# A change to a kernel

A Trainium2 kernel in Tile for eight cores. Each change is traced through the code before it is run; then its result is given, and at the end why.

## The inputs

From the reference program:

~~~python
kernel_name = 'mk_decoder_preln_d1_seqx_r4_385c3f'
~~~

The reference program's inputs, by name, type and shape, before any split over the cores:

~~~text
x: bfloat16 [8, 256, 512]
ctx_2048: bfloat16 [8, 256, 512]
L0_attn_Wq: bfloat16 [512, 512]
L0_attn_bq: bfloat16 [512]
L0_attn_Wk: bfloat16 [512, 512]
L0_attn_bk: bfloat16 [512]
L0_attn_Wv: bfloat16 [512, 512]
L0_attn_bv: bfloat16 [512]
L0_attn_Wo: bfloat16 [512, 512]
L0_attn_bo: bfloat16 [512]
L0_xattn_ssm_kernel: bfloat16 [32, 512]
L0_xattn_D: bfloat16 [32]
L0_ffn_w_router: bfloat16 [8, 512]
L0_ffn_w1: bfloat16 [8, 352, 512]
L0_ffn_w2: bfloat16 [8, 512, 352]
L0_ffn_w3: bfloat16 [8, 352, 512]
~~~

## The kernel

This version passes the check below.

~~~python
import math
import ml_dtypes
import numpy as np
import concourse.bass as bass
from concourse import mybir
BF = mybir.dt.bfloat16
F32 = mybir.dt.float32
ALU = mybir.AluOpType
ACT = mybir.ActivationFunctionType
AX = mybir.AxisListType
H, D, E = 16, 32, 512
NX, FE = 8, 352
OFF = [0, 8, 15, 21, 26, 30, 33, 35, 36]
def input_shard_spec():
    batch = (("core_a", "core_b", "hbm"), None, None)
    return {"x": batch, "ctx_2048": batch}
def _slopes():
    start = 2 ** (-(2 ** -(math.log2(H) - 3)))
    return [start * start**i for i in range(H)]
def _aug_rows():
    bf = ml_dtypes.bfloat16
    a = np.zeros((128, 4, 2, 128), np.float32)
    sl = np.asarray(_slopes(), np.float32)
    for g in range(4):
        for c in range(4):
            a[32 * g + c, c] = 1.0
            a[32 * g + 4 + c, c] = 1.0
            rest = (sl[4 * c + g] * np.arange(256, dtype=np.float32)).reshape(2, 128)
            for r in range(3):
                term = rest.astype(bf).astype(np.float32)
                a[32 * g + 8 + r, c] = term
                rest = rest - term
    return a.astype(bf)
def kernel(tc, ins, outs):
    nc = tc.nc
    out = outs[0]
    slopes = _slopes()
    from contextlib import ExitStack
    with ExitStack() as es:
        cst = es.enter_context(tc.tile_pool(name="cst", bufs=1))
        wts = es.enter_context(tc.tile_pool(name="wts", bufs=1))
        big = es.enter_context(tc.tile_pool(name="big", bufs=1))
        wk = es.enter_context(tc.tile_pool(name="wk", bufs=2))
        sm = es.enter_context(tc.tile_pool(name="sm", bufs=4))
        dr = es.enter_context(tc.tile_pool(name="dr", bufs=1, space=bass.MemoryType.DRAM))
        pp = es.enter_context(tc.tile_pool(name="pp", bufs=6, space=bass.MemoryType.PSUM))
        pa = es.enter_context(tc.tile_pool(name="pa", bufs=1, space=bass.MemoryType.PSUM))
        def ps(shape=(128, 512), dt=F32):
            return pp.tile(list(shape), dt, tag="ps", name="ps")
        xin = big.tile([128, 2, E], BF, name="xin", tag="xin")
        nc.sync.dma_start(out=xin[:], in_=ins["x"][0].rearrange("(t p) e -> p t e", p=128))
        xp = big.tile([128, 2, E], BF, name="xp")
        for t in range(2):
            nc.sync.dma_start(out=xp[:, t, :],
                              in_=ins["x"][0, t * 128 : (t + 1) * 128].rearrange("(h j) e -> j h e", j=8))
        kern = big.tile([32, 640], BF, name="kern")
        dcol = big.tile([32, 1], BF, name="dcol")
        nc.scalar.dma_start(out=kern[:, 128:640], in_=ins["L0_xattn_ssm_kernel"][:, :])
        nc.scalar.dma_start(out=dcol[:], in_=ins["L0_xattn_D"][:].rearrange("(h o) -> h o", o=1))
        nc.vector.memset(kern[:, 0:128], 0.0)
        nc.vector.tensor_add(kern[:, 128:129], kern[:, 128:129], dcol[:])
        kscr = dr.tile([32, 640], BF, name="kscr")
        nc.scalar.dma_start(out=kscr[:, :], in_=kern[:])
        aug_d = nc.inline_tensor(_aug_rows(), name="aug_rows")
        aug = cst.tile([128, 4, 2, 128], BF, name="aug")
        nc.scalar.dma_start(out=aug[:], in_=aug_d[:, :, :, :])
        bqk = cst.tile([128, 2, 4], BF, name="bqk")
        with nc.allow_non_contiguous_dma(reason="small bias columns"):
            nc.scalar.dma_start(out=bqk[:, 0, :], in_=ins["L0_attn_bq"][:].rearrange("(c p) -> p c", p=128))
            nc.scalar.dma_start(out=bqk[:, 1, :], in_=ins["L0_attn_bk"][:].rearrange("(c p) -> p c", p=128))
        bvb = cst.tile([128, E], BF, name="bvb")
        bob = cst.tile([128, E], BF, name="bob")
        nc.scalar.dma_start(out=bvb[:], in_=ins["L0_attn_bv"][:].partition_broadcast(128))
        nc.scalar.dma_start(out=bob[:], in_=ins["L0_attn_bo"][:].partition_broadcast(128))
        wrt = cst.tile([128, 4, NX], BF, name="wrt")
        with nc.allow_non_contiguous_dma(reason="small router"):
            for c in range(4):
                nc.scalar.dma_start(
                    out=wrt[:, c, :],
                    in_=ins["L0_ffn_w_router"][:, c * 128 : (c + 1) * 128].rearrange("e p -> p e"),
                )
        wqkvo = []
        for n in ("Wq", "Wk", "Wv"):
            w = wts.tile([128, 4, E], BF, name=n)
            nc.sync.dma_start_transpose(out=w[:], in_=ins["L0_attn_" + n][:, :])
            wqkvo.append(w)
        wq, wkk, wv = wqkvo
        ctxT = big.tile([128, 4, 256], BF, name="ctxT")
        nc.sync.dma_start_transpose(out=ctxT[:], in_=ins["ctx_2048"][0])
        wo = wts.tile([128, 4, E], BF, name="wo")
        nc.sync.dma_start_transpose(out=wo[:], in_=ins["L0_attn_Wo"][:, :])
        toep = big.tile([128, 32, 512], BF, name="toep", tag="toep")
        for h0 in range(0, 32, 4):
            src = kscr[h0 : h0 + 4, 1:513]
            src = bass.AP(tensor=src.tensor, offset=src.offset, ap=[[1, 128], [640, 4], [1, 512]])
            nc.gpsimd.dma_start(out=toep[:, h0 : h0 + 4, :], in_=src)
        ident = cst.tile([128, 128], BF, name="ident")
        nc.gpsimd.memset(ident[:], 1.0)
        nc.gpsimd.affine_select(out=ident[:], in_=ident[:], pattern=[[-1, 128]], compare_op=ALU.is_equal,
                                fill=0.0, base=0, channel_multiplier=1)
        flip = cst.tile([128, 128], BF, name="flip")
        nc.gpsimd.memset(flip[:], 1.0)
        nc.gpsimd.affine_select(out=flip[:], in_=flip[:], pattern=[[1, 128]], compare_op=ALU.is_equal,
                                fill=0.0, base=-127, channel_multiplier=1)
        cmask = cst.tile([128, 1, 128], BF, name="cmask")
        nc.gpsimd.memset(cmask[:], 0.0)
        nc.gpsimd.affine_select(out=cmask[:, 0, :], in_=cmask[:, 0, :], pattern=[[1, 128]], compare_op=ALU.is_ge,
                                fill=-1e30, base=0, channel_multiplier=-1)
        mhalf = cst.tile([128, 1], F32, name="mhalf")
        nc.gpsimd.memset(mhalf[:], -0.5)
        dist = cst.tile([128, 384], F32, name="dist")
        nc.gpsimd.iota(dist[:, 0:128], pattern=[[1, 128]], base=0, channel_multiplier=0,
                       allow_small_or_imprecise_dtypes=True)
        nc.gpsimd.iota(dist[:, 128:384], pattern=[[1, 256]], base=0, channel_multiplier=0,
                       allow_small_or_imprecise_dtypes=True)
        nc.gpsimd.affine_select(out=dist[:, 0:128], in_=dist[:, 0:128], pattern=[[-1, 128]], compare_op=ALU.is_ge,
                                fill=-1e30, base=0, channel_multiplier=1)
        nc.gpsimd.affine_select(out=dist[:, 128:384], in_=dist[:, 128:384], pattern=[[-1, 256]], compare_op=ALU.is_ge,
                                fill=-1e30, base=128, channel_multiplier=1)
        bias = cst.tile([128, H, 384], F32, name="bias")
        for h in range(H):
            nc.vector.tensor_scalar(bias[:, h, :], dist[:], float(slopes[h]), None, ALU.mult)
        def layernorm(src, dst):
            st = sm.tile([128, 6], F32, name="st", tag="st")
            mv = sm.tile([128, 2], F32, name="mv", tag="mv")
            ve = sm.tile([128, 1], F32, name="ve", tag="ve")
            rs = sm.tile([128, 1], F32, name="rs", tag="rs")
            nc.vector.bn_stats(st[:], src)
            nc.vector.bn_aggr(mv[:], st[:])
            nc.vector.tensor_scalar(ve[:], mv[:, 1:2], 1e-5, None, ALU.add)
            nc.gpsimd.tensor_tensor(rs[:], ve[:], mhalf[:], ALU.pow)
            nc.vector.tensor_scalar(dst, src, mv[:, 0:1], rs[:], ALU.subtract, ALU.mult)
        kT2 = big.tile([128, 4, 8, 32], BF, name="kT2", tag="kT2")
        for l2 in range(2):
            p = ps((128, 2, 32, 8))
            nc.tensor.matmul(p[:], lhsT=flip[:], rhs=ctxT[:, 2 * l2 : 2 * l2 + 2, :], start=True, stop=True)
            nc.scalar.copy(kT2[:, 2 * l2 : 2 * l2 + 2].rearrange("p l i h -> p l h i"), p[:])
        kv = big.tile([128, 4, 36, 32], BF, name="kv")
        for i in range(8):
            n = 8 - i
            nc.vector.tensor_tensor(
                kv[:, :, OFF[i] : OFF[i + 1], :],
                kT2[:, :, i:8, :],
                kT2[:, :, i : i + 1, :].to_broadcast([128, 4, n, 32]),
                ALU.mult,
            )
        y = big.tile([128, 4, 36, 32], BF, name="y")
        def conv_group(h0, nh, k):
            p = ps((128, 3, 4, 36))
            for hh in range(nh):
                h = h0 + hh
                for d in range(4):
                    nc.tensor.matmul(
                        p[:, hh, d:4, :],
                        lhsT=toep[:, h, d * 128 : (d + 1) * 128],
                        rhs=kv[:, 0 : 4 - d, :, h],
                        start=(d == 0),
                        stop=(d == 3),
                        skip_group_check=True,
                    )
            dst = y[:].rearrange("p l r h -> p h l r")[:, h0 : h0 + nh].rearrange("p h l r -> p h l r")
            if k % 2:
                nc.scalar.copy(dst, p[:, 0:nh])
            else:
                nc.vector.tensor_copy(dst, p[:, 0:nh])
        xb = big.tile([128, 2, E], F32, name="xb", tag="xb")
        xnT = big.tile([128, 4, 256], BF, name="xnT", tag="xnT")
        for t in range(2):
            xn = wk.tile([128, E], BF, name="xn", tag="lnout")
            layernorm(xin[:, t, :], xn[:])
            p = ps((128, 4, 128), BF)
            for c in range(4):
                nc.tensor.transpose(p[:, c, :], xn[:, c * 128 : (c + 1) * 128], ident[:])
            nc.scalar.copy(xnT[:, :, t * 128 : (t + 1) * 128], p[:])
        for t in range(2):
            nc.gpsimd.tensor_tensor(xb[:, t, :], xp[:, t, :], bob[:], ALU.add)
        qT = big.tile([128, 4, 256], BF, name="qT")
        kT = big.tile([128, 4, 256], BF, name="kT")
        bqkf = cst.tile([128, 2, 4], F32, name="bqkf")
        nc.vector.tensor_copy(bqkf[:], bqk[:])
        scale = 1.0 / math.sqrt(D)
        for w, dst, bi in ((wq, qT, 0), (wkk, kT, 1)):
            for c2 in range(2):
                p = ps((128, 2, 256))
                for cc in range(2):
                    c = 2 * c2 + cc
                    for k in range(4):
                        nc.tensor.matmul(p[:, cc, :], lhsT=w[:, k, c * 128 : (c + 1) * 128], rhs=xnT[:, k, :],
                                         start=(k == 0), stop=(k == 3), skip_group_check=True)
                for cc in range(2):
                    c = 2 * c2 + cc
                    nc.vector.tensor_scalar(dst[:, c, :], p[:, cc, :], bqkf[:, bi, c : c + 1],
                                            scale if bi == 0 else 1.0, ALU.add, ALU.mult)
        va = big.tile([128, 2, H, 33], BF, name="va")
        nc.gpsimd.memset(va[:, :, :, 32:33], 1.0)
        for t in range(2):
            p = ps()
            for k in range(4):
                nc.tensor.matmul(p[:], lhsT=xnT[:, k, t * 128 : (t + 1) * 128], rhs=wv[:, k, :],
                                 start=(k == 0), stop=(k == 3))
            nc.vector.tensor_tensor(va[:, t, :, 0:32], p[:].rearrange("p (h d) -> p h d", d=32),
                                    bvb[:].rearrange("p (h d) -> p h d", d=32), ALU.add)
        mneg = big.tile([128, 2, 4, 4], F32, name="mneg")
        mm = big.tile([128, 2, 4, 32], BF, name="mm")
        nc.gpsimd.memset(mm[:], 0.0)
        nc.gpsimd.memset(mm[:, :, :, 8:11], 1.0)
        mT = big.tile([128, 256], BF, name="mT")
        PT = big.tile([128, 3, 4, 4, 128], BF, name="PT")
        x1 = big.tile([128, 2, E], F32, name="x1")
        def attn_tile(t):
            nk = 128 * (t + 1)
            cs = 4 // (t + 1)
            for c0 in range(0, 4, cs):
                tiles = []
                for g in range(4):
                    p = ps((128, cs, nk))
                    tiles.append(p)
                for cc in range(cs):
                    for g in range(4):
                        r = slice(32 * g, 32 * g + 32)
                        nc.tensor.matmul(tiles[g][:, cc, :], lhsT=qT[r, c0 + cc, t * 128 : t * 128 + 128],
                                         rhs=kT[r, c0 + cc, 0:nk], start=True, stop=True, skip_group_check=True)
                for g in range(4):
                    for cc in range(cs):
                        c = c0 + cc
                        h = 4 * c + g
                        junk = wk.tile([128, 256], BF, name="junk")
                        nc.vector.tensor_tensor_reduce(
                            out=junk[:, 0:nk], in0=tiles[g][:, cc, :],
                            in1=bias[:, h, 0:128] if t == 0 else bias[:, h, 128:384],
                            scale=-1.0, scalar=3.0e38, op0=ALU.add, op1=ALU.min,
                            accum_out=mneg[:, t, g, c : c + 1])
            nc.vector.tensor_copy(mm[:, t, :, 0:4], mneg[:, t])
            nc.vector.tensor_tensor(mm[:, t, :, 4:8], mneg[:, t], mm[:, t, :, 0:4], ALU.subtract)
            p = ps((128, 128), BF)
            nc.tensor.transpose(p[:], mm[:, t].rearrange("p g r -> p (g r)"), ident[:])
            nc.vector.tensor_copy(mT[:, t * 128 : (t + 1) * 128], p[:])
            for kt in range(t + 1):
                slot = t + kt
                tiles = [ps((128, 4, 128)) for _ in range(4)]
                if kt == t:
                    for g in range(4):
                        nc.tensor.matmul(tiles[g][:], lhsT=ident[:], rhs=cmask[:].to_broadcast([128, 4, 128]),
                                         start=True, stop=False, skip_group_check=True)
                for c in range(4):
                    for g in range(4):
                        r = slice(32 * g, 32 * g + 32)
                        qs = slice(t * 128, t * 128 + 128)
                        nc.tensor.matmul(tiles[g][:, c, :], lhsT=kT[r, c, kt * 128 : kt * 128 + 128],
                                         rhs=qT[r, c, qs], start=(kt != t), stop=False, skip_group_check=True)
                        nc.tensor.matmul(tiles[g][:, c, :], lhsT=aug[r, c, kt, :],
                                         rhs=mT[r, qs], start=False, stop=True, skip_group_check=True)
                for g in range(4):
                    nc.scalar.activation(PT[:, slot, g], tiles[g][:], ACT.Exp)
            o = wk.tile([128, E], BF, name="o")
            for hb in range(2):
                p = ps((128, 8, 33))
                for hh in range(8):
                    h = 8 * hb + hh
                    c, g = h // 4, h % 4
                    for kt in range(t + 1):
                        nc.tensor.matmul(p[:, hh, :], lhsT=PT[:, t + kt, g, c, :], rhs=va[:, kt, h, :],
                                         start=(kt == 0), stop=(kt == t), skip_group_check=True)
                rc = sm.tile([128, 8, 1], F32, name="rc", tag="rc")
                nc.vector.reciprocal(rc[:], p[:, :, 32:33])
                nc.vector.tensor_tensor(o[:, hb * 256 : (hb + 1) * 256].rearrange("p (h d) -> p h d", d=32),
                                        p[:, :, 0:32], rc[:].to_broadcast([128, 8, 32]), ALU.mult)
            pT = ps((128, 4, 128), BF)
            for c in range(4):
                nc.tensor.transpose(pT[:, c, :], o[:, c * 128 : (c + 1) * 128], ident[:])
            oT = wk.tile([128, 4, 128], BF, name="oT")
            nc.scalar.copy(oT[:].rearrange("p c (j h) -> p c h j", j=8), pT[:].rearrange("p c (h j) -> p c h j", j=8))
            p = ps()
            for c in range(4):
                nc.tensor.matmul(p[:], lhsT=oT[:, c, :], rhs=wo[:, c, :], start=(c == 0), stop=(c == 3))
            nc.vector.tensor_tensor(x1[:, t, :], p[:], xb[:, t, :], ALU.add)
        attn_tile(0)
        attn_tile(1)
        k = 0
        for h0 in range(0, 32, 3):
            conv_group(h0, min(3, 32 - h0), k)
            k += 1
        w1T, w3T, w2T = [], [], []
        NW = 2 * 4 * FE + 3 * E
        wtail = big.tile([128, 3, NW], BF, name="wtail", tag="toep")
        for e in range(NX):
            if e < 5:
                wfull = wts.tile([128, NW], BF, name=f"wx{e}")[:]
            else:
                wfull = wtail[:, e - 5, :]
            t1 = wfull[:, 0 : 4 * FE].rearrange("p (k f) -> p k f", f=FE)
            t3 = wfull[:, 4 * FE : 8 * FE].rearrange("p (k f) -> p k f", f=FE)
            t2 = wfull[:, 8 * FE :].rearrange("p (k f) -> p k f", f=E)
            nc.sync.dma_start_transpose(out=t1[:], in_=ins["L0_ffn_w1"][e])
            nc.sync.dma_start_transpose(out=t3[:], in_=ins["L0_ffn_w3"][e])
            for j, f0 in enumerate((0, 128, 224)):
                nc.sync.dma_start_transpose(out=t2[:, j : j + 1, :], in_=ins["L0_ffn_w2"][e][:, f0 : f0 + 128])
            nc.gpsimd.memset(t2[0:32, 2, :], 0.0)
            w1T.append(t1)
            w3T.append(t3)
            w2T.append(t2)
        x2 = big.tile([128, 2, E], F32, name="x2", tag="xb")
        xn3T = big.tile([128, 4, 256], BF, name="xn3T", tag="xnT")
        cwB = big.tile([128, NX, 256], BF, name="cwB", tag="kT2")
        def xattn_tile(t):
            hs = slice(16 * t, 16 * t + 16)
            qn = wk.tile([128, E], BF, name="qn", tag="lnout")
            layernorm(x1[:, t, :], qn[:])
            p = ps((128, 4, 128), BF)
            for c in range(4):
                nc.tensor.transpose(p[:, c, :], qn[:, c * 128 : (c + 1) * 128], ident[:])
            q2 = wk.tile([128, 4, 8, 16], BF, name="q2")
            nc.scalar.copy(q2[:].rearrange("p l i h -> p l (i h)"), p[:])
            P = wk.tile([128, 4, 8, 8, 16], BF, name="P", bufs=1)
            for i in range(8):
                n = 8 - i
                nc.vector.tensor_tensor(P[:, :, i, i:8, :], y[:, :, OFF[i] : OFF[i + 1], hs],
                                        q2[:, :, i : i + 1, :].to_broadcast([128, 4, n, 16]), ALU.mult)
                if i < 7:
                    nc.vector.tensor_tensor(P[:, :, i + 1 : 8, i, :], y[:, :, OFF[i] + 1 : OFF[i + 1], hs],
                                            q2[:, :, i + 1 : 8, :], ALU.mult)
            pacc = ps()
            for l in range(4):
                for r in range(8):
                    nc.tensor.matmul(pacc[:, l * 128 : (l + 1) * 128], lhsT=P[:, l, r].rearrange("p j h -> p (j h)"),
                                     rhs=ident[:], start=(r == 0), stop=(r == 7), skip_group_check=True)
            nc.vector.tensor_tensor(x2[:, t, :], pacc[:], x1[:, t, :], ALU.add)
            xn3 = wk.tile([128, E], BF, name="xn3", tag="lnout")
            layernorm(x2[:, t, :], xn3[:])
            p = ps((128, 4, 128), BF)
            for c in range(4):
                nc.tensor.transpose(p[:, c, :], xn3[:, c * 128 : (c + 1) * 128], ident[:])
            ts_ = slice(t * 128, t * 128 + 128)
            nc.scalar.copy(xn3T[:, :, ts_], p[:])
            pl = ps((128, NX))
            for c in range(4):
                nc.tensor.matmul(pl[:], lhsT=xn3T[:, c, ts_], rhs=wrt[:, c, :], start=(c == 0), stop=(c == 3))
            lg = sm.tile([128, NX], F32, name="lg", tag="lg")
            nc.vector.tensor_copy(lg[:], pl[:])
            m8 = sm.tile([128, 8], F32, name="m8", tag="m8")
            nc.vector.max(m8[:], lg[:])
            nm = sm.tile([128, 1], F32, name="nm", tag="nm")
            nc.vector.tensor_scalar(nm[:], m8[:, 0:1], -1.0, None, ALU.mult)
            ex = sm.tile([128, NX], F32, name="ex", tag="ex")
            nc.scalar.activation(ex[:], lg[:], ACT.Exp, bias=nm[:])
            mk = sm.tile([128, NX], F32, name="mk", tag="mk")
            nc.vector.tensor_scalar(mk[:], lg[:], m8[:, 1:2], None, ALU.is_ge)
            nc.vector.tensor_mul(ex[:], ex[:], mk[:])
            sw = sm.tile([128, 1], F32, name="sw", tag="sw")
            nc.vector.reduce_sum(sw[:], ex[:], axis=AX.X)
            nc.vector.reciprocal(sw[:], sw[:])
            cw = sm.tile([128, NX], BF, name="cw", tag="cw")
            nc.vector.tensor_scalar(cw[:], ex[:], sw[:], None, ALU.mult)
            for e4 in range(2):
                p = ps((128, 4, 128))
                for ee in range(4):
                    e = 4 * e4 + ee
                    nc.tensor.matmul(p[:, ee, :], lhsT=cw[:, e : e + 1].to_broadcast([128, 128]), rhs=ident[:],
                                     start=True, stop=True, skip_group_check=True)
                nc.scalar.copy(cwB[:, 4 * e4 : 4 * e4 + 4, ts_], p[:])
        xattn_tile(0)
        xattn_tile(1)
        acc = [pa.tile([128, E], F32, name=f"acc{t}") for t in range(2)]
        for e in range(NX):
            gw = wk.tile([128, 3, 256], BF, name="gw", bufs=3)
            for j, f0 in enumerate((0, 128, 224)):
                p = ps((128, 2, 256))
                for k in range(4):
                    nc.tensor.matmul(p[:, 0, :], lhsT=w1T[e][:, k, f0 : f0 + 128], rhs=xn3T[:, k, :],
                                     start=(k == 0), stop=(k == 3), skip_group_check=True)
                for k in range(4):
                    nc.tensor.matmul(p[:, 1, :], lhsT=w3T[e][:, k, f0 : f0 + 128], rhs=xn3T[:, k, :],
                                     start=(k == 0), stop=(k == 3), skip_group_check=True)
                s = wk.tile([128, 256], BF, name="s", bufs=3)
                nc.scalar.activation(s[:], p[:, 0, :], ACT.Silu)
                nc.vector.tensor_tensor(gw[:, j, :], s[:], p[:, 1, :], ALU.mult)
                nc.vector.tensor_tensor(gw[:, j, :], gw[:, j, :], cwB[:, e, :], ALU.mult)
            for t in range(2):
                for j in range(3):
                    nc.tensor.matmul(acc[t][:], lhsT=gw[:, j, t * 128 : (t + 1) * 128], rhs=w2T[e][:, j, :],
                                     start=(e == 0 and j == 0), stop=(e == NX - 1 and j == 2))
        fin = big.tile([128, 2, E], BF, name="fin", tag="xin")
        for t in range(2):
            nc.vector.tensor_tensor(fin[:, t, :], acc[t][:], x2[:, t, :], ALU.add)
        every = dr.tile([128, 8, 2, E], BF, name="every")
        with tc.collective(replica_groups=[list(range(8))], shared_outs=[every[:]], sems=1) as cc:
            (recv,) = cc.sems
            inc = cc.remote_dma_broadcast_einops(every[:], fin[:], remote_sem=recv, repeat="R p t e -> S p R t e")
            cc.wait_inc(recv, inc, acquire=[every[:]])
        for b in range(8):
            for t in range(2):
                nc.sync.dma_start(out=out[b, t * 128 : (t + 1) * 128].rearrange("(h j) e -> j h e", j=8),
                                  in_=every[:, b, t, :])
~~~

## The check

Each version is built for the chip and then run in the instruction-level simulator with its race detector on. The run must end, and the outputs must be finite and agree with the reference within bounds. A version can fail by a data race, a semaphore race, a deadlock, NaN or inf, wrong values, a read of memory that it has not written, or a refusal by the build. The simulator fills memory that was never written with NaN and refuses most reads of bytes that still belong to an earlier tile. Tile gives a tile its slot at its first write; tiles of one tag take their slots in the order in which the code first writes them, while other ready work may be reordered; a deadlock over slots is found when the kernel is built. The race detector takes semaphore waits and drains, with what follows from them, as order. Queue order serves between TensorE's matmuls and transposes, except in the row-tile case below; on another engine it does not order a compute instruction's write after an earlier compute instruction's read, whatever the distance. It also counts as data races, when nothing orders them, two engines on one PSUM bank and 32-partition quadrant, reads included; two matmuls from different row tiles of one tiling mode into one bank and quadrant; and two Pool instructions in which different Q7 cores both read or both write the same 16 partitions, the cores being counted from each operand's start partition. A wait on an engine's compute instruction covers its earlier compute instructions. Most reads of SBUF or PSUM bytes last written under another tensor's name are refused, padding included.

## Change 1, to the kernel above

~~~diff
--- before.py
+++ after.py
@@ -3,6 +3,7 @@
 import numpy as np
 import concourse.bass as bass
 from concourse import mybir
+from concourse.libnrt import ArmIdentity, PhysicalAddress, get_dma_mask_from_physical
 BF = mybir.dt.bfloat16
 F32 = mybir.dt.float32
 ALU = mybir.AluOpType
@@ -43,71 +44,80 @@
         wk = es.enter_context(tc.tile_pool(name="wk", bufs=2))
         sm = es.enter_context(tc.tile_pool(name="sm", bufs=4))
         dr = es.enter_context(tc.tile_pool(name="dr", bufs=1, space=bass.MemoryType.DRAM))
-        pp = es.enter_context(tc.tile_pool(name="pp", bufs=6, space=bass.MemoryType.PSUM))
-        pa = es.enter_context(tc.tile_pool(name="pa", bufs=1, space=bass.MemoryType.PSUM))
+        pp = es.enter_context(tc.tile_pool(name="pp", bufs=8, space=bass.MemoryType.PSUM))
         def ps(shape=(128, 512), dt=F32):
             return pp.tile(list(shape), dt, tag="ps", name="ps")
         xin = big.tile([128, 2, E], BF, name="xin", tag="xin")
         nc.sync.dma_start(out=xin[:], in_=ins["x"][0].rearrange("(t p) e -> p t e", p=128))
+        wqkvo = {}
+        def load_w(n):
+            w = wts.tile([128, 4, E], BF, name=n)
+            nc.sync.dma_start_transpose(out=w[:], in_=ins["L0_attn_" + n][:, :])
+            wqkvo[n] = w
+        kern = big.tile([32, 640], BF, name="kern")
+        dcol = big.tile([32, 1], BF, name="dcol")
+        brow = cst.tile([1, 4, E], BF, name="brow")
+        wrow = cst.tile([8, E], BF, name="wrow")
+        aug_d = nc.inline_tensor(_aug_rows(), name="aug_rows")
+        aug = cst.tile([128, 4, 2, 128], BF, name="aug")
+        load_w("Wq")
+        for i, n in enumerate(("bq", "bk", "bv", "bo")):
+            nc.scalar.dma_start(out=brow[0:1, i, :], in_=ins["L0_attn_" + n][:].rearrange("(o e) -> o e", o=1))
+        nc.scalar.dma_start(out=kern[:, 128:640], in_=ins["L0_xattn_ssm_kernel"][:, :])
+        nc.scalar.dma_start(out=dcol[:], in_=ins["L0_xattn_D"][:].rearrange("(h o) -> h o", o=1))
+        nc.scalar.dma_start(out=wrow[:], in_=ins["L0_ffn_w_router"][:, :])
+        load_w("Wk")
+        ctxT = big.tile([128, 4, 256], BF, name="ctxT")
+        nc.sync.dma_start_transpose(out=ctxT[:], in_=ins["ctx_2048"][0])
+        nc.sync.dma_start(out=aug[:], in_=aug_d[:, :, :, :])
+        load_w("Wv")
+        nc.vector.memset(kern[:, 0:128], 0.0)
+        nc.vector.tensor_add(kern[:, 128:129], kern[:, 128:129], dcol[:])
+        kscr = dr.tile([32, 640], BF, name="kscr")
+        nc.sync.dma_start(out=kscr[:, :], in_=kern[:])
+        toep = big.tile([128, 32, 512], BF, name="toep", tag="toep")
+        def load_toep(h0, n):
+            src = kscr[h0 : h0 + n, 1:513]
+            src = bass.AP(tensor=src.tensor, offset=src.offset, ap=[[1, 128], [640, n], [1, 512]])
+            nc.sync.dma_start(out=toep[:, h0 : h0 + n, :], in_=src)
         xp = big.tile([128, 2, E], BF, name="xp")
         for t in range(2):
             nc.sync.dma_start(out=xp[:, t, :],
                               in_=ins["x"][0, t * 128 : (t + 1) * 128].rearrange("(h j) e -> j h e", j=8))
-        kern = big.tile([32, 640], BF, name="kern")
-        dcol = big.tile([32, 1], BF, name="dcol")
-        nc.scalar.dma_start(out=kern[:, 128:640], in_=ins["L0_xattn_ssm_kernel"][:, :])
-        nc.scalar.dma_start(out=dcol[:], in_=ins["L0_xattn_D"][:].rearrange("(h o) -> h o", o=1))
-        nc.vector.memset(kern[:, 0:128], 0.0)
-        nc.vector.tensor_add(kern[:, 128:129], kern[:, 128:129], dcol[:])
-        kscr = dr.tile([32, 640], BF, name="kscr")
-        nc.scalar.dma_start(out=kscr[:, :], in_=kern[:])
-        aug_d = nc.inline_tensor(_aug_rows(), name="aug_rows")
-        aug = cst.tile([128, 4, 2, 128], BF, name="aug")
-        nc.scalar.dma_start(out=aug[:], in_=aug_d[:, :, :, :])
-        bqk = cst.tile([128, 2, 4], BF, name="bqk")
-        with nc.allow_non_contiguous_dma(reason="small bias columns"):
-            nc.scalar.dma_start(out=bqk[:, 0, :], in_=ins["L0_attn_bq"][:].rearrange("(c p) -> p c", p=128))
-            nc.scalar.dma_start(out=bqk[:, 1, :], in_=ins["L0_attn_bk"][:].rearrange("(c p) -> p c", p=128))
-        bvb = cst.tile([128, E], BF, name="bvb")
-        bob = cst.tile([128, E], BF, name="bob")
-        nc.scalar.dma_start(out=bvb[:], in_=ins["L0_attn_bv"][:].partition_broadcast(128))
-        nc.scalar.dma_start(out=bob[:], in_=ins["L0_attn_bo"][:].partition_broadcast(128))
-        wrt = cst.tile([128, 4, NX], BF, name="wrt")
-        with nc.allow_non_contiguous_dma(reason="small router"):
-            for c in range(4):
-                nc.scalar.dma_start(
-                    out=wrt[:, c, :],
-                    in_=ins["L0_ffn_w_router"][:, c * 128 : (c + 1) * 128].rearrange("e p -> p e"),
-                )
-        wqkvo = []
-        for n in ("Wq", "Wk", "Wv"):
-            w = wts.tile([128, 4, E], BF, name=n)
-            nc.sync.dma_start_transpose(out=w[:], in_=ins["L0_attn_" + n][:, :])
-            wqkvo.append(w)
-        wq, wkk, wv = wqkvo
-        ctxT = big.tile([128, 4, 256], BF, name="ctxT")
-        nc.sync.dma_start_transpose(out=ctxT[:], in_=ins["ctx_2048"][0])
-        wo = wts.tile([128, 4, E], BF, name="wo")
-        nc.sync.dma_start_transpose(out=wo[:], in_=ins["L0_attn_Wo"][:, :])
-        toep = big.tile([128, 32, 512], BF, name="toep", tag="toep")
-        for h0 in range(0, 32, 4):
-            src = kscr[h0 : h0 + 4, 1:513]
-            src = bass.AP(tensor=src.tensor, offset=src.offset, ap=[[1, 128], [640, 4], [1, 512]])
-            nc.gpsimd.dma_start(out=toep[:, h0 : h0 + 4, :], in_=src)
+        load_w("Wo")
+        load_toep(0, 8)
+        load_toep(8, 8)
+        load_toep(16, 8)
+        load_toep(24, 8)
+        wq, wkk, wv, wo = (wqkvo[n] for n in ("Wq", "Wk", "Wv", "Wo"))
+        w13 = {}
+        w2c = {}
+        wtail = None
+        def load_w13(e0):
+            if e0 == 6:
+                v = wtail[:, 0 : 16 * FE].rearrange("p (a k f) -> p a k f", a=2, k=4)
+            else:
+                v = wts.tile([128, 2, 4, 2 * FE], BF, name=f"w13_{e0}")[:]
+            for a, n in enumerate(("L0_ffn_w1", "L0_ffn_w3")):
+                nc.sync.dma_start_transpose(out=v[:, a], in_=ins[n][e0 : e0 + 2].rearrange("e f h -> (e f) h"))
+            for e in (e0, e0 + 1):
+                w13[e] = [v[:, a, :, (e - e0) * FE : (e - e0 + 1) * FE] for a in range(2)]
+        def load_w2(e0):
+            if e0 == 4:
+                v = wtail[:, 16 * FE :].rearrange("p (a e f) -> p a e f", a=3, f=E)
+            else:
+                v = wts.tile([128, 3, 4, E], BF, name=f"w2_{e0}")[:]
+            rows = ins["L0_ffn_w2"][e0 : e0 + 4].rearrange("e h f -> (e h) f")
+            for j, f0 in enumerate((0, 128, 224)):
+                nc.sync.dma_start_transpose(out=v[:, j : j + 1].rearrange("p a e f -> p a (e f)"),
+                                            in_=rows[:, f0 : f0 + 128])
+            nc.gpsimd.memset(v[0:32, 2], 0.0)
+            for e in range(e0, e0 + 4):
+                w2c[e] = v[:, :, e - e0, :]
         ident = cst.tile([128, 128], BF, name="ident")
         nc.gpsimd.memset(ident[:], 1.0)
         nc.gpsimd.affine_select(out=ident[:], in_=ident[:], pattern=[[-1, 128]], compare_op=ALU.is_equal,
                                 fill=0.0, base=0, channel_multiplier=1)
-        flip = cst.tile([128, 128], BF, name="flip")
-        nc.gpsimd.memset(flip[:], 1.0)
-        nc.gpsimd.affine_select(out=flip[:], in_=flip[:], pattern=[[1, 128]], compare_op=ALU.is_equal,
-                                fill=0.0, base=-127, channel_multiplier=1)
-        cmask = cst.tile([128, 1, 128], BF, name="cmask")
-        nc.gpsimd.memset(cmask[:], 0.0)
-        nc.gpsimd.affine_select(out=cmask[:, 0, :], in_=cmask[:, 0, :], pattern=[[1, 128]], compare_op=ALU.is_ge,
-                                fill=-1e30, base=0, channel_multiplier=-1)
-        mhalf = cst.tile([128, 1], F32, name="mhalf")
-        nc.gpsimd.memset(mhalf[:], -0.5)
         dist = cst.tile([128, 384], F32, name="dist")
         nc.gpsimd.iota(dist[:, 0:128], pattern=[[1, 128]], base=0, channel_multiplier=0,
                        allow_small_or_imprecise_dtypes=True)
@@ -117,9 +127,15 @@
                                 fill=-1e30, base=0, channel_multiplier=1)
         nc.gpsimd.affine_select(out=dist[:, 128:384], in_=dist[:, 128:384], pattern=[[-1, 256]], compare_op=ALU.is_ge,
                                 fill=-1e30, base=128, channel_multiplier=1)
-        bias = cst.tile([128, H, 384], F32, name="bias")
-        for h in range(H):
-            nc.vector.tensor_scalar(bias[:, h, :], dist[:], float(slopes[h]), None, ALU.mult)
+        mhalf = cst.tile([128, 1], F32, name="mhalf")
+        nc.vector.memset(mhalf[:], -0.5)
+        ones = cst.tile([1, 256], BF, name="ones")
+        nc.vector.memset(ones[:], 1.0)
+        bias = big.tile([128, H, 384], F32, name="bias", tag="bias")
+        def bias_rows(h0, h1):
+            for h in range(h0, h1):
+                nc.vector.tensor_scalar(bias[:, h, :], dist[:], float(slopes[h]), None, ALU.mult)
+        bias_rows(0, 4)
         def layernorm(src, dst):
             st = sm.tile([128, 6], F32, name="st", tag="st")
             mv = sm.tile([128, 2], F32, name="mv", tag="mv")
@@ -130,40 +146,6 @@
             nc.vector.tensor_scalar(ve[:], mv[:, 1:2], 1e-5, None, ALU.add)
             nc.gpsimd.tensor_tensor(rs[:], ve[:], mhalf[:], ALU.pow)
             nc.vector.tensor_scalar(dst, src, mv[:, 0:1], rs[:], ALU.subtract, ALU.mult)
-        kT2 = big.tile([128, 4, 8, 32], BF, name="kT2", tag="kT2")
-        for l2 in range(2):
-            p = ps((128, 2, 32, 8))
-            nc.tensor.matmul(p[:], lhsT=flip[:], rhs=ctxT[:, 2 * l2 : 2 * l2 + 2, :], start=True, stop=True)
-            nc.scalar.copy(kT2[:, 2 * l2 : 2 * l2 + 2].rearrange("p l i h -> p l h i"), p[:])
-        kv = big.tile([128, 4, 36, 32], BF, name="kv")
-        for i in range(8):
-            n = 8 - i
-            nc.vector.tensor_tensor(
-                kv[:, :, OFF[i] : OFF[i + 1], :],
-                kT2[:, :, i:8, :],
-                kT2[:, :, i : i + 1, :].to_broadcast([128, 4, n, 32]),
-                ALU.mult,
-            )
-        y = big.tile([128, 4, 36, 32], BF, name="y")
-        def conv_group(h0, nh, k):
-            p = ps((128, 3, 4, 36))
-            for hh in range(nh):
-                h = h0 + hh
-                for d in range(4):
-                    nc.tensor.matmul(
-                        p[:, hh, d:4, :],
-                        lhsT=toep[:, h, d * 128 : (d + 1) * 128],
-                        rhs=kv[:, 0 : 4 - d, :, h],
-                        start=(d == 0),
-                        stop=(d == 3),
-                        skip_group_check=True,
-                    )
-            dst = y[:].rearrange("p l r h -> p h l r")[:, h0 : h0 + nh].rearrange("p h l r -> p h l r")
-            if k % 2:
-                nc.scalar.copy(dst, p[:, 0:nh])
-            else:
-                nc.vector.tensor_copy(dst, p[:, 0:nh])
-        xb = big.tile([128, 2, E], F32, name="xb", tag="xb")
         xnT = big.tile([128, 4, 256], BF, name="xnT", tag="xnT")
         for t in range(2):
             xn = wk.tile([128, E], BF, name="xn", tag="lnout")
@@ -172,12 +154,23 @@
             for c in range(4):
                 nc.tensor.transpose(p[:, c, :], xn[:, c * 128 : (c + 1) * 128], ident[:])
             nc.scalar.copy(xnT[:, :, t * 128 : (t + 1) * 128], p[:])
-        for t in range(2):
-            nc.gpsimd.tensor_tensor(xb[:, t, :], xp[:, t, :], bob[:], ALU.add)
+        bias_rows(4, 16)
+        flip = cst.tile([128, 128], BF, name="flip")
+        nc.gpsimd.memset(flip[:], 1.0)
+        nc.gpsimd.affine_select(out=flip[:], in_=flip[:], pattern=[[1, 128]], compare_op=ALU.is_equal,
+                                fill=0.0, base=-127, channel_multiplier=1)
+        cmask = cst.tile([128, 1, 128], BF, name="cmask")
+        nc.gpsimd.memset(cmask[:], 0.0)
+        nc.gpsimd.affine_select(out=cmask[:, 0, :], in_=cmask[:, 0, :], pattern=[[1, 128]], compare_op=ALU.is_ge,
+                                fill=-1e30, base=0, channel_multiplier=-1)
+        va = big.tile([128, 2, H, 33], BF, name="va")
+        nc.gpsimd.memset(va[:, :, :, 32:33], 1.0)
+        mneg = big.tile([128, 2, 4, 4], F32, name="mneg")
+        mm = big.tile([128, 2, 4, 32], BF, name="mm")
+        nc.gpsimd.memset(mm[:], 0.0)
+        nc.gpsimd.memset(mm[:, :, :, 8:11], 1.0)
         qT = big.tile([128, 4, 256], BF, name="qT")
         kT = big.tile([128, 4, 256], BF, name="kT")
-        bqkf = cst.tile([128, 2, 4], F32, name="bqkf")
-        nc.vector.tensor_copy(bqkf[:], bqk[:])
         scale = 1.0 / math.sqrt(D)
         for w, dst, bi in ((wq, qT, 0), (wkk, kT, 1)):
             for c2 in range(2):
@@ -186,35 +179,18 @@
                     c = 2 * c2 + cc
                     for k in range(4):
                         nc.tensor.matmul(p[:, cc, :], lhsT=w[:, k, c * 128 : (c + 1) * 128], rhs=xnT[:, k, :],
-                                         start=(k == 0), stop=(k == 3), skip_group_check=True)
-                for cc in range(2):
-                    c = 2 * c2 + cc
-                    nc.vector.tensor_scalar(dst[:, c, :], p[:, cc, :], bqkf[:, bi, c : c + 1],
-                                            scale if bi == 0 else 1.0, ALU.add, ALU.mult)
-        va = big.tile([128, 2, H, 33], BF, name="va")
-        nc.gpsimd.memset(va[:, :, :, 32:33], 1.0)
-        for t in range(2):
-            p = ps()
-            for k in range(4):
-                nc.tensor.matmul(p[:], lhsT=xnT[:, k, t * 128 : (t + 1) * 128], rhs=wv[:, k, :],
-                                 start=(k == 0), stop=(k == 3))
-            nc.vector.tensor_tensor(va[:, t, :, 0:32], p[:].rearrange("p (h d) -> p h d", d=32),
-                                    bvb[:].rearrange("p (h d) -> p h d", d=32), ALU.add)
-        mneg = big.tile([128, 2, 4, 4], F32, name="mneg")
-        mm = big.tile([128, 2, 4, 32], BF, name="mm")
-        nc.gpsimd.memset(mm[:], 0.0)
-        nc.gpsimd.memset(mm[:, :, :, 8:11], 1.0)
+                                         start=(k == 0), stop=False, skip_group_check=True)
+                    nc.tensor.matmul(p[:, cc, :], lhsT=brow[0:1, bi, c * 128 : (c + 1) * 128], rhs=ones[:],
+                                     start=False, stop=True, skip_group_check=True)
+                nc.scalar.activation(dst[:, 2 * c2 : 2 * c2 + 2, :], p[:], ACT.Copy, scale=scale if bi == 0 else 1.0)
         mT = big.tile([128, 256], BF, name="mT")
         PT = big.tile([128, 3, 4, 4, 128], BF, name="PT")
         x1 = big.tile([128, 2, E], F32, name="x1")
-        def attn_tile(t):
+        def row_max(t):
             nk = 128 * (t + 1)
             cs = 4 // (t + 1)
             for c0 in range(0, 4, cs):
-                tiles = []
-                for g in range(4):
-                    p = ps((128, cs, nk))
-                    tiles.append(p)
+                tiles = [ps((128, cs, nk)) for _ in range(4)]
                 for cc in range(cs):
                     for g in range(4):
                         r = slice(32 * g, 32 * g + 32)
@@ -232,9 +208,18 @@
                             accum_out=mneg[:, t, g, c : c + 1])
             nc.vector.tensor_copy(mm[:, t, :, 0:4], mneg[:, t])
             nc.vector.tensor_tensor(mm[:, t, :, 4:8], mneg[:, t], mm[:, t, :, 0:4], ALU.subtract)
+        def v_proj():
+            for t in range(2):
+                p = ps()
+                for k in range(4):
+                    nc.tensor.matmul(p[:], lhsT=xnT[:, k, t * 128 : (t + 1) * 128], rhs=wv[:, k, :],
+                                     start=(k == 0), stop=False)
+                nc.tensor.matmul(p[:], lhsT=ones[0:1, 0:128], rhs=brow[0:1, 2, :], start=False, stop=True)
+                nc.scalar.copy(va[:, t, :, 0:32], p[:].rearrange("p (h d) -> p h d", d=32))
+        def probs(t):
             p = ps((128, 128), BF)
             nc.tensor.transpose(p[:], mm[:, t].rearrange("p g r -> p (g r)"), ident[:])
-            nc.vector.tensor_copy(mT[:, t * 128 : (t + 1) * 128], p[:])
+            nc.scalar.copy(mT[:, t * 128 : (t + 1) * 128], p[:])
             for kt in range(t + 1):
                 slot = t + kt
                 tiles = [ps((128, 4, 128)) for _ in range(4)]
@@ -252,6 +237,7 @@
                                          rhs=mT[r, qs], start=False, stop=True, skip_group_check=True)
                 for g in range(4):
                     nc.scalar.activation(PT[:, slot, g], tiles[g][:], ACT.Exp)
+        def attn_out(t):
             o = wk.tile([128, E], BF, name="o")
             for hb in range(2):
                 p = ps((128, 8, 33))
@@ -272,36 +258,69 @@
             nc.scalar.copy(oT[:].rearrange("p c (j h) -> p c h j", j=8), pT[:].rearrange("p c (h j) -> p c h j", j=8))
             p = ps()
             for c in range(4):
-                nc.tensor.matmul(p[:], lhsT=oT[:, c, :], rhs=wo[:, c, :], start=(c == 0), stop=(c == 3))
-            nc.vector.tensor_tensor(x1[:, t, :], p[:], xb[:, t, :], ALU.add)
-        attn_tile(0)
-        attn_tile(1)
-        k = 0
-        for h0 in range(0, 32, 3):
-            conv_group(h0, min(3, 32 - h0), k)
-            k += 1
-        w1T, w3T, w2T = [], [], []
-        NW = 2 * 4 * FE + 3 * E
-        wtail = big.tile([128, 3, NW], BF, name="wtail", tag="toep")
-        for e in range(NX):
-            if e < 5:
-                wfull = wts.tile([128, NW], BF, name=f"wx{e}")[:]
+                nc.tensor.matmul(p[:], lhsT=oT[:, c, :], rhs=wo[:, c, :], start=(c == 0), stop=False)
+            nc.tensor.matmul(p[:], lhsT=ones[0:1, 0:128], rhs=brow[0:1, 3, :], start=False, stop=True)
+            nc.vector.tensor_tensor(x1[:, t, :], p[:], xp[:, t, :], ALU.add)
+        kT2 = big.tile([128, 4, 8, 32], BF, name="kT2", tag="kT2")
+        kv = big.tile([128, 4, 36, 32], BF, name="kv")
+        y = big.tile([128, 4, 36, 32], BF, name="y")
+        def ctx_pairs():
+            for l2 in range(2):
+                p = ps((128, 2, 32, 8))
+                nc.tensor.matmul(p[:], lhsT=flip[:], rhs=ctxT[:, 2 * l2 : 2 * l2 + 2, :], start=True, stop=True)
+                nc.scalar.copy(kT2[:, 2 * l2 : 2 * l2 + 2].rearrange("p l i h -> p l h i"), p[:])
+            for i in range(8):
+                n = 8 - i
+                nc.gpsimd.tensor_tensor(
+                    kv[:, :, OFF[i] : OFF[i + 1], :],
+                    kT2[:, :, i:8, :],
+                    kT2[:, :, i : i + 1, :].to_broadcast([128, 4, n, 32]),
+                    ALU.mult,
+                )
+        def conv_group(h0, nh, engine):
+            p = ps((128, 3, 4, 36))
+            for hh in range(nh):
+                h = h0 + hh
+                for d in range(4):
+                    nc.tensor.matmul(
+                        p[:, hh, d:4, :],
+                        lhsT=toep[:, h, d * 128 : (d + 1) * 128],
+                        rhs=kv[:, 0 : 4 - d, :, h],
+                        start=(d == 0),
+                        stop=(d == 3),
+                        skip_group_check=True,
+                    )
+            dst = y[:].rearrange("p l r h -> p h l r")[:, h0 : h0 + nh]
+            if engine == "act":
+                nc.scalar.copy(dst, p[:, 0:nh])
             else:
-                wfull = wtail[:, e - 5, :]
-            t1 = wfull[:, 0 : 4 * FE].rearrange("p (k f) -> p k f", f=FE)
-            t3 = wfull[:, 4 * FE : 8 * FE].rearrange("p (k f) -> p k f", f=FE)
-            t2 = wfull[:, 8 * FE :].rearrange("p (k f) -> p k f", f=E)
-            nc.sync.dma_start_transpose(out=t1[:], in_=ins["L0_ffn_w1"][e])
-            nc.sync.dma_start_transpose(out=t3[:], in_=ins["L0_ffn_w3"][e])
-            for j, f0 in enumerate((0, 128, 224)):
-                nc.sync.dma_start_transpose(out=t2[:, j : j + 1, :], in_=ins["L0_ffn_w2"][e][:, f0 : f0 + 128])
-            nc.gpsimd.memset(t2[0:32, 2, :], 0.0)
-            w1T.append(t1)
-            w3T.append(t3)
-            w2T.append(t2)
-        x2 = big.tile([128, 2, E], F32, name="x2", tag="xb")
+                nc.vector.tensor_copy(dst, p[:, 0:nh])
+        row_max(0)
+        ctx_pairs()
+        v_proj()
+        row_max(1)
+        load_w13(0)
+        load_w2(0)
+        load_w13(2)
+        probs(0)
+        load_w13(4)
+        attn_out(0)
+        probs(1)
+        for h0 in (0, 3, 6):
+            conv_group(h0, 3, "act")
+        attn_out(1)
+        for h0 in (9, 12):
+            conv_group(h0, 3, "act")
+        conv_group(15, 1, "act")
+        x2 = big.tile([128, 2, E], F32, name="x2")
         xn3T = big.tile([128, 4, 256], BF, name="xn3T", tag="xnT")
         cwB = big.tile([128, NX, 256], BF, name="cwB", tag="kT2")
+        wrt = cst.tile([128, 4, NX], BF, name="wrt")
+        p = ps((128, 4, NX), BF)
+        for c in range(4):
+            nc.tensor.transpose(p[:, c, :], wrow[:, c * 128 : (c + 1) * 128], ident[0:8, 0:8])
+        nc.vector.tensor_copy(wrt[:], p[:])
+        Pb = big.tile([128, 2, 4, 8, 8, 16], BF, name="P", tag="bias")
         def xattn_tile(t):
             hs = slice(16 * t, 16 * t + 16)
             qn = wk.tile([128, E], BF, name="qn", tag="lnout")
@@ -311,7 +330,7 @@
                 nc.tensor.transpose(p[:, c, :], qn[:, c * 128 : (c + 1) * 128], ident[:])
             q2 = wk.tile([128, 4, 8, 16], BF, name="q2")
             nc.scalar.copy(q2[:].rearrange("p l i h -> p l (i h)"), p[:])
-            P = wk.tile([128, 4, 8, 8, 16], BF, name="P", bufs=1)
+            P = Pb[:, t]
             for i in range(8):
                 n = 8 - i
                 nc.vector.tensor_tensor(P[:, :, i, i:8, :], y[:, :, OFF[i] : OFF[i + 1], hs],
@@ -359,17 +378,25 @@
                                      start=True, stop=True, skip_group_check=True)
                 nc.scalar.copy(cwB[:, 4 * e4 : 4 * e4 + 4, ts_], p[:])
         xattn_tile(0)
+        for h0 in (16, 19, 22, 25):
+            conv_group(h0, 3, "act")
+        conv_group(28, 2, "act")
+        conv_group(30, 2, "act")
+        wtail = big.tile([128, 32 * 512], BF, name="wtail", tag="toep")
+        wtail = wtail[:, 0 : 16 * FE + 12 * E]
+        load_w2(4)
+        load_w13(6)
         xattn_tile(1)
-        acc = [pa.tile([128, E], F32, name=f"acc{t}") for t in range(2)]
+        acc = [ps() for t in range(2)]
         for e in range(NX):
             gw = wk.tile([128, 3, 256], BF, name="gw", bufs=3)
             for j, f0 in enumerate((0, 128, 224)):
                 p = ps((128, 2, 256))
                 for k in range(4):
-                    nc.tensor.matmul(p[:, 0, :], lhsT=w1T[e][:, k, f0 : f0 + 128], rhs=xn3T[:, k, :],
+                    nc.tensor.matmul(p[:, 0, :], lhsT=w13[e][0][:, k, f0 : f0 + 128], rhs=xn3T[:, k, :],
                                      start=(k == 0), stop=(k == 3), skip_group_check=True)
                 for k in range(4):
-                    nc.tensor.matmul(p[:, 1, :], lhsT=w3T[e][:, k, f0 : f0 + 128], rhs=xn3T[:, k, :],
+                    nc.tensor.matmul(p[:, 1, :], lhsT=w13[e][1][:, k, f0 : f0 + 128], rhs=xn3T[:, k, :],
                                      start=(k == 0), stop=(k == 3), skip_group_check=True)
                 s = wk.tile([128, 256], BF, name="s", bufs=3)
                 nc.scalar.activation(s[:], p[:, 0, :], ACT.Silu)
@@ -377,17 +404,31 @@
                 nc.vector.tensor_tensor(gw[:, j, :], gw[:, j, :], cwB[:, e, :], ALU.mult)
             for t in range(2):
                 for j in range(3):
-                    nc.tensor.matmul(acc[t][:], lhsT=gw[:, j, t * 128 : (t + 1) * 128], rhs=w2T[e][:, j, :],
+                    nc.tensor.matmul(acc[t][:], lhsT=gw[:, j, t * 128 : (t + 1) * 128], rhs=w2c[e][:, j, :],
                                      start=(e == 0 and j == 0), stop=(e == NX - 1 and j == 2))
         fin = big.tile([128, 2, E], BF, name="fin", tag="xin")
         for t in range(2):
             nc.vector.tensor_tensor(fin[:, t, :], acc[t][:], x2[:, t, :], ALU.add)
-        every = dr.tile([128, 8, 2, E], BF, name="every")
-        with tc.collective(replica_groups=[list(range(8))], shared_outs=[every[:]], sems=1) as cc:
-            (recv,) = cc.sems
-            inc = cc.remote_dma_broadcast_einops(every[:], fin[:], remote_sem=recv, repeat="R p t e -> S p R t e")
-            cc.wait_inc(recv, inc, acquire=[every[:]])
-        for b in range(8):
-            for t in range(2):
-                nc.sync.dma_start(out=out[b, t * 128 : (t + 1) * 128].rearrange("(h j) e -> j h e", j=8),
-                                  in_=every[:, b, t, :])
+        land = dr.tile([8, 2, 128, E], BF, name="land")
+        phys = {ArmIdentity(k, n=128).logical: k for k in range(128)}
+        dst_rows = [land[:, t].rearrange("b (h j) e -> b j h e", j=8) for t in range(2)]
+        with tc.collective(replica_groups=[list(range(8))], shared_outs=[land[:]], sems=2) as cc:
+            for arm in tc.SwitchCoreId([mybir.EngineType.Pool], n=128):
+                me = arm.logical % 8
+                root = phys[arm.logical - me]
+                if me == 0:
+                    cc.wait_entry_barrier(synchronizes=[land[:]])
+                    counts = [bin(get_dma_mask_from_physical(phys[arm.logical + r], root)).count("1")
+                              for r in range(1, 8)]
+                    for t in range(2):
+                        cc.wait_inc(cc.sems[t], sum(counts), acquire=[land[:]])
+                    nc.gpsimd.dma_start(out=out[1:8].rearrange("b t e -> b (t e)"),
+                                        in_=land[1:8].rearrange("b t p e -> b (t p e)"))
+                else:
+                    pa = PhysicalAddress.from_phys(root, node_id=arm.node_id_4)
+                    for t in range(2):
+                        cc.remote_dma(dst_rows[t][me], fin[:, t, :], remote_sem=cc.sems[t], pid=pa.pnc,
+                                      routing_id=pa.rid, dma_engine_mask=get_dma_mask_from_physical(int(arm), root))
+        for t in range(2):
+            nc.scalar.dma_start(out=out[0, t * 128 : (t + 1) * 128].rearrange("(h j) e -> j h e", j=8),
+                                in_=fin[:, t, :])
~~~

### Trace

1. Hunks in diff order.
 - Import of `ArmIdentity`, `PhysicalAddress`, `get_dma_mask_from_physical`.
 - Pools: `pp` goes from 6 to 8 banks and `pa` goes away.
 - Loads: reordered. `brow` and `wrow` replace `bqk`, `bvb`, `bob` and the strided `wrt`. `kscr`, `aug` and `toep` move to the sync queue.
 - FFN weights: `load_w13` takes two experts per transpose, `load_w2` takes four; `wtail` holds the last ones under tag `toep`.
 - `bias` moves to `big` under its own tag; `mhalf` and `ones` are set on VectorE.
 - Q, K, V and O biases become K=1 matmuls; evacuation moves to ScalarE; `xb` goes.
 - `attn_tile` is split into `row_max`, `probs`, `attn_out`, and the V projection becomes `v_proj`; the `kv` products move to Pool.
 - Convolutions are spread around `xattn_tile`; `P` becomes `Pb` under tag `bias`.
 - `acc` comes from tag `ps`.
 - The gather becomes seven sends into `land` on one root core.

2. Does SBUF still fit? In bytes per partition:
 - `cst`: 4096+1024+2048+256+1536+32+512+256+256+64 = 10080.
 - `wts`: 4×4096 + 3×11264 + 12288 = 62464.
 - `big`: about 117216, with `toep` 32768, `bias` 24576, PT 12288, `kv` and `y` 9216 each.
 - `wk`: 15360. `sm`: 12 tags × 4 × 32 = 1536.
 
 The sum is 206656 against about 212,800, a margin of about 6,150. By the same count the earlier version took 208768, so the change shrinks the total.

3. PSUM: 8 × 2 KiB is the whole 16 KiB, and `pa` no longer claims banks. In the FFN, expert 0 first writes three `p` tiles, then `acc[0]`, then `acc[1]`. From then on two slots are held and six serve `p`. Slots come from a free pool, so a later `p` takes a released bank and need not wait for `acc`. `row_max` and `probs` hold four tiles plus at most one transpose. No cycle forms.

4. K=1 matmuls: `lhsT=brow[0:1, bi, c*128...]` is [1,128] and `rhs=ones[:]` is [1,256], giving [128,256]. Both operands start at partition 0. For cc=0 the sequence is k=0 with start, k=1..3, then the bias with `start=False, stop=True`; only then does cc=1 start. The Trainium skill's PSUM page says a start clears the bank's bits but not its data, so finished cc=0 survives. Could a different row tile meet this bank? The only small-K matmul in the tile is at row 0; the others use the whole array. An earlier tenant with rows 32g has been read out before its slot is reused. `ACT.Copy` with `scale` then gives (qx+b)·scale, equal to the old ADD then MULT.

5. V and O: `ones[0:1,0:128]` against `brow[0:1,2,:]` adds bv to every row, and row 3 adds bo. Then `x1 = p + xp` replaces `p + (xp + bob)`. Same value.

6. Router: `wrow[:, c*128:...]` is [8,128] with `ident[0:8,0:8]`, output [128,8] bf16 in a bf16 tile. Runs are 8 elements, even and aligned to 4 bytes, so the pairwise transpose write lands correctly. Four disjoint 16-byte blocks fill `p`, and one copy makes `wrt`.

7. Toeplitz: `ap=[[1,128],[640,8],[1,512]]` from element 1. The last element of a row is 1+127+511 = 639, inside 640. Four loads cover heads 0, 8, 16, 24. The write of `kscr` precedes them as a tracked dependency; sharing the sync queue alone would not order completion.

8. FFN weights. `load_w13(0)`: input [704,512], output [128,4,704]; 704 is a multiple of 16. Expert 1 is columns 352..703. `load_w2(0)`: rows [2048,352] sliced to [2048,128], output [128,1,2048]; `v[:, :, e-e0, :]` picks one expert's 512. `memset(v[0:32, 2], 0.0)` zeroes the repeated f=224..255. Does the tail fit? 16·352 + 12·512 = 11776 of 16384 elements. The nested functions read `wtail` when called, after its rebinding, so None is not met. All eight experts have entries: 0..5 and 6,7 in `w13`; 0..3 and 4..7 in `w2c`.

9. Tag reuse. `toep` is last read by `conv_group(30, 2, ...)`, before the first write of `wtail` in code. `bias` is last read in `row_max(1)`, before `Pb`. `kT2` is last read in `ctx_pairs`, before `cwB`. `xnT` is last read in `v_proj`, before `xn3T`. Each release hangs on those readers.

10. Convolution coverage: 0..14 by five groups and 15 alone precede `xattn_tile(0)`, which reads heads 0..15. Then 16..27, 28..29 and 30..31 precede `xattn_tile(1)`. `P[:, :, i, i:8]` and `P[:, :, i+1:8, i]` fill all 64 pairs, so no unwritten byte is read.

11. Pool: the `kv` products take SBUF operands only, all starting at partition 0, so core k keeps its partitions 16k..16k+15. The memset on 0:32 also starts at 0. `mhalf` now crosses from VectorE to Pool, a dependency Tile makes into a wait.

12. Transposes: all still issue from sync, so there is one stream. The overlap that corrupts two streams does not arise, and Tile also serializes transposes against remote sends.

13. Gather. Core me (1..7) sends `fin[:, t, :]`, 128 rows ordered (j h), into `land[me,t]` viewed as j h e, the same permutation the old output DMA used. Root then copies `land[1:8]` as [7,131072] to `out[1:8]` in natural order. Block `land[0]` is neither written nor read. Could the wait be met early? Each t has its own semaphore, and root waits for the sum of mask popcounts over r=1..7, with each sender using the same mask function on (sender, root). All increments are needed. Both waits precede the copy on Pool, with `acquire=[land[:]]`.

14. Does a sender wait for root? `wait_entry_barrier` is printed only in root's arm; how `remote_dma` takes the barrier is left out, and the Trainium skill does not say. Nothing printed writes `land` on root before the sends.

15. Other cores write only `out[0]`, with their own batch, and leave `out[1:8]` alone. Whether their outputs are compared is not printed. Root's own set is complete: row 0 from `fin`, rows 1..7 from `land`, disjoint.

16. Weighing: no certain fault follows from the printed lines. The riskiest new access is root's read of `land[1:8]`, closed by `cc.wait_inc(cc.sems[t], sum(counts), acquire=[land[:]])`. What remains is builder behaviour around the collective and unwritten rows on non-root cores. The forecast is a pass.

Verdict before the run: it passes the check (chance of passing: 73 in 100).

### Result

The version passed the check.

## Why change 1 passed

A near version produced NaN or inf:

~~~text
concourse.bass_interp.WorkerFailure: Worker process crashed during simulation: 7 (exit code 1), 8 (exit code 1)
Worker 7 raised bass_rust.NonfiniteError: land_1442 has 917504 nan elements, 100%
(The other workers' errors are in this exception's `raised`, and on stderr.)
~~~

From that version to this one:

~~~diff
--- before.py
+++ after.py
@@ -423,4 +423,6 @@
                     for t in range(2):
                         cc.wait_inc(cc.sems[t], sum(counts), acquire=[land[:]])
+                    nc.gpsimd.dma_start(out=out[1:8].rearrange("b t e -> b (t e)"),
+                                        in_=land[1:8].rearrange("b t p e -> b (t p e)"))
                 else:
                     pa = PhysicalAddress.from_phys(root, node_id=arm.node_id_4)
@@ -431,3 +433,2 @@
             nc.scalar.dma_start(out=out[0, t * 128 : (t + 1) * 128].rearrange("(h j) e -> j h e", j=8),
                                 in_=fin[:, t, :])
-        nc.sync.dma_start(out=out[1:8].rearrange("b t e -> b (t e)"), in_=land[1:8].rearrange("b t p e -> b (t p e)"))
~~~

The easiest break is the read of `land` on cores that receive nothing. Only the `me == 0` arm announces counts, and only the root's memory gets rows: each sender's `cc.remote_dma(dst_rows[t][me], fin[:, t, :], ...)` addresses `root`. On the seven other cores `land` is never written.

The near version copied `land[1:8]` to `out[1:8]` with `nc.sync.dma_start` after the join, so every core ran it. Worker 7's message, 917504 NaN elements at 100%, equals 7·2·128·512: all of `land[1:8]`, untouched fill on a core that sent its rows away. That worker 8 failed for the same reason is likely; its own error is not printed.

Here the copy stands inside `if me == 0:`, so only the core that receives the rows reads them. `wait_inc` itself holds no engine; it declares the count, and the later read of `land`, named in `acquire=[land[:]]`, waits for it. Both totals are declared before the copy in the same arm, so it waits for both semaphores. The rule that the simulator fills never-written memory with NaN is the check's; the declaring role of `wait_inc` is a settled fact of the tools.

The trace in hindsight. The forecast was right. Steps 13 and 16 decided it: root's copy reads `land[1:8]` after both acquires. The arm placement that spares the other cores was not named as the guard; step 15 came near with "leave `out[1:8]` alone".

Step 3's "a later `p` takes a released bank and need not wait for `acc`" is true of the release of `acc` only, not of its first write: tiles of one tag are first written in code order, so expert 1's first `p` comes after both `acc` first writes. With 8 slots and 3+2 tiles at expert 0, no deadlock follows.

Step 1 is loose twice: the "seven sends" are fourteen, two from each of seven senders, and the O projection is still evacuated by `nc.vector.tensor_tensor`. Step 13's "Both waits precede the copy on Pool" holds only because the copy reads a buffer named in `acquire=`; the two calls themselves run nothing on Pool.

Step 14 rested on left-out lines. The pass settles its barrier doubt and step 15's output doubt for the check only; the chip was not run.

To carry over. When a gather sends rows to one core only and nothing else in the kernel writes the landing buffer, check that every read of the landing buffer stands in that core's arm, after `wait_inc` calls that name the buffer in `acquire=`; elsewhere it was never written.
